# A change to a kernel

A Trainium2 kernel in raw Bass. Each change is traced through the code before it is run; then its result is given, and at the end why.

## The inputs

The reference program's inputs, by name, type and shape:

~~~text
x: float32 [16, 256, 256]
ctx_1024: float32 [16, 120, 256]
mask_BxS2_bk1: bool [16, 120]
L0_attn_ln1_g: float32 [256]
L0_attn_ln1_b: float32 [256]
L0_attn_ln2_g: float32 [256]
L0_attn_ln2_b: float32 [256]
L0_attn_time_decay: float32 [256]
L0_attn_time_first: float32 [256]
L0_attn_tmk: float32 [1, 1, 256]
L0_attn_tmv: float32 [1, 1, 256]
L0_attn_tmr: float32 [1, 1, 256]
L0_attn_Wk: float32 [256, 256]
L0_attn_Wv: float32 [256, 256]
L0_attn_Wr: float32 [256, 256]
L0_attn_Wo: float32 [256, 256]
L0_attn_f_tmk: float32 [1, 1, 256]
L0_attn_f_tmr: float32 [1, 1, 256]
L0_attn_fWk: float32 [1024, 256]
L0_attn_fWr: float32 [256, 256]
L0_attn_fWv: float32 [256, 1024]
L0_xattn_Wq: float32 [256, 256]
L0_xattn_Wk: float32 [256, 256]
L0_xattn_Wv: float32 [256, 256]
L0_xattn_Wo: float32 [256, 256]
L0_ffn_W_in: float32 [256, 1024]
L0_ffn_b_in: float32 [1024]
L0_ffn_W_out: float32 [1024, 256]
L0_ffn_b_out: float32 [256]
~~~

## The kernel

This version passes the check below. Parts that the changes do not touch are left out, as marked.

~~~python
from contextlib import ExitStack
import concourse.bass as bass
from concourse import mybir
ALU = mybir.AluOpType
ACT = mybir.ActivationFunctionType
AX = mybir.AxisListType
F32 = mybir.dt.float32
BF16 = mybir.dt.bfloat16
F32R = mybir.dt.float32r
I32 = mybir.dt.int32
P = 128
B, T, C = 16, 256, 256
S2 = 120
H, HD = 16, 16
HID = 1024
N = B * T
NT = N // P
# ... lines 18 to 20 left out
G = B // GB
CC = C // P
HC = HID // P
# ... lines 24 to 28 left out
def wait(eng, sem, g, per=1, k=0, back=0):
# ... lines 30 to 49 left out
class Memory:
    def __init__(self, nc, stack, whole=None, side="left"):
        self.nc, self.stack, self.whole, self.side = nc, stack, whole or stack, side
    def sb(self, name, shape, dt=F32):
        return self.stack.enter_context(self.nc.sbuf_tensor(name, list(shape), dt, side=self.side))
    def ps(self, name, shape=(P, 512), dt=F32):
        return self.stack.enter_context(self.nc.psum_tensor(name, list(shape), dt))
    def sem(self, name):
        return self.whole.enter_context(self.nc.semaphore(name))
# ... lines 59 to 74 left out
def refine(chain, dve, rstd, t, v):
    chain.link(dve.tensor_tensor(t, rstd, rstd, ALU.mult))
    chain.link(dve.tensor_tensor(t, t, v, ALU.mult))
    chain.link(dve.tensor_scalar(t, t, -0.5, 1.5, ALU.mult, ALU.add))
    chain.link(dve.tensor_tensor(rstd, rstd, t, ALU.mult))
def variance(chain, dve, stats, msum, var, vpe, t):
    chain.link(dve.tensor_tensor(msum, stats[:, :, 1], stats[:, :, 4], ALU.add))
    chain.link(dve.tensor_tensor(t, stats[:, :, 1], stats[:, :, 4], ALU.subtract))
    chain.link(dve.tensor_tensor(var, stats[:, :, 2], stats[:, :, 5], ALU.add))
    chain.link(dve.scalar_tensor_tensor(t, t, 0.25, t, ALU.mult, ALU.mult))
    chain.link(dve.scalar_tensor_tensor(var, var, 1.0 / C, t, ALU.mult, ALU.add))
    chain.link(dve.tensor_scalar(vpe, var, EPS, None, ALU.add))
# ... lines 87 to 99 left out
ROWS = HD * len(TERMS)
MASK_ROW = ROWS
MASKED = 1e30
LOADS = 4
STORES = 2
PIECES = 4
# ... lines 106 to 108 left out
def prepare_pass(nc, shared, dram):
    with ExitStack() as stack:
        m = Memory(nc, stack, shared["whole"])
# ... lines 112 to 115 left out
        ctx = m.sb("s_ctx", [S2, B, C])
# ... lines 117 to 119 left out
        values = m.sb("s_values", [S2, B, C])
# ... lines 121 to 125 left out
        mask_in = m.sb("s_mask_in", [B, S2], mybir.dt.uint8)
        mask_add = m.sb("s_mask_add", [B, S2], BF16)
        ps_c, ps_k, ps_v = ([m.ps(f"s_ps_{n}{i}") for i in range(2)] for n in "ckv")
        s = {n: m.sem("s_" + n) for n in """par_in w_in mask_in mask_add ident ctx_tr ctx_t k k1
            k_rest k2 k3 v v_out stored stats w_raw_in w_o1_in others w_hi w_lo exp_decay decay rows rows_set""".split()}
# ... lines 131 to 141 left out
        with nc.Block() as block:
            @block.sync
            def _(sp):
                x_tiles = dram["x"].rearrange("(n p) c -> p n c", p=P)
                contexts = dram["ctx"].rearrange("b s c -> s b c")
                def load_context(n):
                    some = slice(n * B // STORES, (n + 1) * B // STORES)
                    sp.dma_start(ctx[:, some, :], contexts[:, some, :]).then_inc(ctx_in[n], 16)
                def load_x(n):
                    some = slice(n * NT // LOADS, (n + 1) * NT // LOADS)
                    sp.dma_start(xs[:, some, :], x_tiles[:, some, :]).then_inc(x_in[n], 16)
# ... lines 153 to 167 left out
                for n in range(PIECES):
                    seqs = slice(n * B // PIECES, (n + 1) * B // PIECES)
                    done = (n + 1) * G // PIECES
                    sp.wait_ge(s["v_out"], done)
                    sp.dma_start(dram["values"][:, seqs, :], values[:, seqs, :]).then_inc(s["stored"], 16)
                    for part, ready in enumerate(("k1", "k2", "k3")):
                        sp.wait_ge(s[ready], done)
# ... lines 175 to 179 left out
            def _(pool):
# ... lines 181 to 184 left out
                pool.memset(decay_row[:], 0.0).then_inc(s["rows"], 1)
                pool.wait_ge(s["decay"], 1)
                pool.wait_ge(s["rows"], 1)
                for c in range(CC):
                    two = slice(c * GB, (c + 1) * GB)
                    pool.tensor_scalar(decay_row[:, two, :], decay_row[:, two, :], decay[:, c:c + 1], None, ALU.add).then_inc(s["rows"], 1)
                pool.wait_ge(s["rows"], 1 + CC)
                pool.memset(decay_row[:, :, 0:1], NEG_HUGE).then_inc(s["rows_set"], 1)
                for product in range(PRODUCED):
                    for c in range(CC):
                        for n, (parts, factor) in enumerate(((w_now, par[:, TMK + product, c:c + 1]), (w_before, others[:, product, c:c + 1]))):
                            pool.wait_ge(s["w_hi"], (product * CC + c) * 2 + n + 1)
                            pool.tensor_scalar(scaled[:], w_raw[:, product, c, :], factor, None, ALU.mult).then_inc(s["rows_set"], 1)
                            pool.wait_ge(s["rows_set"], (product * CC + c) * 2 + n + 2)
                            pool.tensor_tensor(parts[1][:, product, c, :], scaled[:], parts[0][:, product, c, :].bitcast(F32),
                                               ALU.subtract).then_inc(s["w_lo"], 1)
                            pool.wait_ge(s["w_lo"], (product * CC + c) * 2 + n + 1)
            @block.scalar
            def _(act):
                act.wait_ge(s["par_in"], 16)
                act.activation(rise[:], par[:, DECAY, :], ACT.Exp).then_inc(s["exp_decay"], 1)
                def high_parts(product):
                    if product == 0:
                        act.wait_ge(s["w_raw_in"], 16 * PRODUCED)
                        act.wait_ge(s["others"], 1)
                    for c in range(CC):
                        for parts, factor in ((w_now, par[:, TMK + product, c:c + 1]), (w_before, others[:, product, c:c + 1])):
                            act.activation(parts[0][:, product, c, :], w_raw[:, product, c, :], ACT.Copy, scale=factor).then_inc(s["w_hi"], 1)
# ... lines 213 to 216 left out
                def step(g, i):
# ... lines 218 to 222 left out
                    act.activation(values[:, bass.ds(g * GB, GB), :], ps_v[i][0:S2, :].rearrange("s (b c) -> s b c", b=GB),
# ... lines 224 to 235 left out
            def _(dve):
                dve.wait_ge(s["mask_in"], 16)
                dve.tensor_scalar(mask_add[:], mask_in[:], -1.0, MASKED, ALU.add, ALU.mult).then_inc(s["mask_add"], 1)
                dve.wait_ge(s["par_in"], 16)
                dve.tensor_scalar(others[:], par[:, TMK:TMK + PRODUCED, :], -1.0, 1.0, ALU.mult, ALU.add).then_inc(s["others"], 1)
# ... lines 241 to 246 left out
                def step(g, i):
                    wait(dve, s["k1"], g)
                    wait(dve, s["k3"], g, back=2)
                    dve.tensor_tensor(by_sequence(k_rest[i][:]), by_sequence(chunks(ps_k[i])), keys(0, g), ALU.subtract).then_inc(s["k_rest"], 1)
# ... lines 251 to 254 left out
                    dve.tensor_tensor(keys(2, g), by_sequence(k_rest[i][:]), keys(1, g), ALU.subtract).then_inc(s["k3"], 1)
                def factors():
# ... lines 257 to 264 left out
                    chain.link(dve.tensor_scalar(vpe_y, var_y, EPS, None, ALU.add))
# ... lines 266 to 346 left out
FACTOR_STEPS = 14
def factors(pool, stats, small, part, factor, root):
    a, z = FACTORS_OF[part % 2]
    msum, var, vpe, t, rstd, shift = (small[:, i, a:z] for i in (0, 1, 2, 3, 7, 8))
    done = part * FACTOR_STEPS
    def link(ins):
        nonlocal done
        done += 1
        ins.then_inc(factor, 1)
        pool.wait_ge(factor, done)
    link(pool.tensor_tensor(msum, stats[:, a:z, 1], stats[:, a:z, 4], ALU.add))
    link(pool.tensor_tensor(t, stats[:, a:z, 1], stats[:, a:z, 4], ALU.subtract))
    link(pool.tensor_tensor(var, stats[:, a:z, 2], stats[:, a:z, 5], ALU.add))
# ... lines 360 to 362 left out
    link(pool.tensor_tensor(var, var, t, ALU.add))
    link(pool.tensor_scalar(vpe, var, EPS, None, ALU.add))
# ... lines 365 to 367 left out
    link(pool.tensor_scalar(t, t, -0.5, 1.5, ALU.mult, ALU.add))
# ... lines 369 to 371 left out
def inverse_root(act, small, part, factor, root):
# ... lines 373 to 376 left out
    act.activation(small[:, 7, a:z], small[:, 4, a:z], ACT.Exp, scale=-0.5).then_inc(root, 1)
def mixes_pass(nc, shared, dram):
    with ExitStack() as stack:
        m = Memory(nc, stack, shared["whole"])
# ... lines 381 to 400 left out
        def whole(buf):
# ... lines 402 to 425 left out
        with nc.Block() as block:
            @block.sync
            def _(sp):
# ... lines 429 to 434 left out
                for raw, name in zip(shared["p_raw"], ("W_in_t", "W_out")):
                    sp.dma_start(raw[:], dram[name].rearrange("(h p) c -> p h c", p=P)).then_inc(cs["next_in"], 16)
# ... lines 437 to 440 left out
            def _(pool):
# ... lines 442 to 450 left out
                def low_weights(n, raw, parts):
                    pool.wait_ge(cs["w_hi"], n)
                    pool.tensor_tensor(parts[1][:], raw, parts[0][:].bitcast(F32), ALU.subtract).then_inc(cs["w_lo"], 1)
                def difference(g):
                    for c in range(CC):
                        wait(pool, cs["xn"], g, CC, c)
                        wait(pool, cs["mixed"], g, 2 * CC, 2 * CC - 1, back=1)
                        pool.tensor_tensor(pair(diff, c), c_xn[:, c, :, 1:T + 1], c_xn[:, c, :, 0:T], ALU.subtract).then_inc(cs["diff"], 1)
                def step(g):
                    for half in range(2):
                        pool.tensor_tensor(two(xs, g, half), two(xs, g, half), two(x1s, g, half), ALU.add).then_inc(cs["sum"], 1)
# ... lines 462 to 480 left out
            def _(act):
                def skipped(n):
                    act.activation(x1s[:, n:n + 1, :], xs[:, n:n + 1, :], ACT.Identity, bias=shift[:, n:n + 1],
                                   scale=rstd[:, n:n + 1]).then_inc(s["y"], 1)
                def normalised(g, j):
# ... lines 486 to 488 left out
                    act.activation(yhat[:, j:j + 1, :], xs[:, n:n + 1, :], ACT.Identity, bias=shift_y[:, n:n + 1],
                                   scale=rstd_y[:, n:n + 1]).then_inc(s["yhat"], 1)
# ... lines 491 to 494 left out
                def affine(g, i):
                    for c in range(CC):
                        wait(act, s["transposed"], g, CC, c)
                        wait(act, s["lo"], g, back=1)
                        act.activation(xn[:, c], ps_t[:, c, :].rearrange("p (b t) -> p b t", b=GB), ACT.Identity,
                                       bias=par[:, LN1_B, c:c + 1], scale=par[:, LN1_G, c:c + 1]).then_inc(s["xn"], 1)
# ... lines 501 to 503 left out
                def step(g, i):
# ... lines 505 to 510 left out
                    for c in range(CC):
                        two = slice(c * GB, (c + 1) * GB)
                        act.activation(at(e_new)[:, two, :], delta[:, two, :], ACT.Relu, bias=decay[:, c:c + 1],
                                       scale=-1.0).then_inc(s["new"], 1)
                    wait(act, s["new"], g, CC + 1, CC - 1)
                    act.activation(at(e_new), at(e_new), ACT.Exp, scale=-1.0).then_inc(s["new"], 1)
                    for c in range(CC):
                        two = slice(c * GB, (c + 1) * GB)
                        act.activation(at(e_old)[:, two, :], delta[:, two, :], ACT.Relu, bias=rise[:, c:c + 1]).then_inc(s["arg_old"], 1)
                    wait(act, s["arg_old"], g, CC, CC - 1)
                    act.activation(at(e_old), at(e_old), ACT.Exp, scale=-1.0).then_inc(s["old"], 1)
# ... lines 522 to 535 left out
                    act.activation(gate[:], gate[:], ACT.Exp, bias=GATE_LOG, scale=-1.0).then_inc(s["gate"], 1)
# ... lines 537 to 541 left out
                    act.activation(den[:], den[:], ACT.Exp, scale=-1.0).then_inc(s["rden"], 1)
                def root(part):
                    inverse_root(act, p_small if part == 2 else small, part, cs["factor"], cs["root"])
                def high_weights(raw, parts, came):
                    act.wait_ge(cs[came], 16)
                    act.activation(parts[0][:], raw, ACT.Copy).then_inc(cs["w_hi"], 1)
                def channel_normalise(g):
                    for j in range(GT):
# ... lines 550 to 552 left out
                        act.activation(yhat[:, j:j + 1, :], x1s[:, one, :], ACT.Identity, bias=c_shift[:, one],
                                       scale=c_rstd[:, one]).then_inc(cs["xhat"], 1)
                def project_normalise():
                    for j in range(GT):
                        if j == 0:
                            wait(act, cs["transposed"], G - 1, CC, CC - 1)
                        act.activation(yhat[:, j:j + 1, :], xs[:, j:j + 1, :], ACT.Identity, bias=p_small[:, 8, j:j + 1],
                                       scale=p_small[:, 7, j:j + 1]).then_inc(cs["xhat"], 1)
                def channel_affine(g):
                    for c in range(CC):
                        wait(act, cs["transposed"], g, CC, c)
                        wait(act, cs["mixed"], g, 2 * CC, 2 * CC - 1, back=1)
                        act.activation(c_xn[:, c, :, 1:T + 1], bank(ps_t, c), ACT.Identity, bias=col(LN2_B, c),
                                       scale=col(LN2_G, c)).then_inc(cs["xn"], 1)
# ... lines 567 to 572 left out
                def channel_step(g):
# ... lines 574 to 588 left out
                    for half in range(2):
                        wait(act, cs["r"], g, 2, half)
                        wait(act, cs["x"], g, 2, half, back=1)
                        act.activation(gated[:, half, :], ps_r[:, half, :], ACT.Tanh, scale=0.5).then_inc(cs["th"], 1)
# ... lines 593 to 624 left out
            def _(dve):
                def low_part(g, i):
                    wait(dve, s["hi"], g)
                    wait(dve, s["r"], g, CC, CC - 1, back=2)
                    dve.tensor_tensor(x_lo[i][:, :, :, 1:T + 1], xn[:], x_hi[i][:, :, :, 1:T + 1].bitcast(F32),
                                      ALU.subtract).then_inc(s["lo"], 1)
                def exponents(g):
                    wait(dve, s["k"], g, CC, CC - 1)
                    dve.tensor_tensor_scan(whole(top), whole(decay_row), ps_k[:].rearrange("p c t -> p (c t)"), NEG_HUGE,
                                           ALU.add, ALU.max).then_inc(s["top"], 1)
                    wait(dve, s["top"], g)
                    wait(dve, s["arg_old"], g, CC, CC - 1, back=1)
                    dve.tensor_tensor(later(delta), sequences(ps_k)[:, :, 1:T], top[:, :, 0:T - 1], ALU.subtract).then_inc(s["delta"], 1)
                    wait(dve, s["delta"], g)
                    for c in range(CC):
                        two = slice(c * GB, (c + 1) * GB)
                        dve.tensor_scalar(later(ratio)[:, two, :], later(delta)[:, two, :], par[:, FIRST, c:c + 1], LOG_RATIO,
                                          ALU.add, ALU.min).then_inc(s["limit"], 1)
# ... lines 643 to 651 left out
                def denominator(g):
                    wait(dve, s["old"], g)
                    dve.tensor_tensor_scan(whole(den_s), whole(e_old), whole(e_new), 0.0, ALU.mult, ALU.add).then_inc(s["den_s"], 1)
                def sums(g):
                    wait(dve, s["ratio"], g)
                    wait(dve, s["den_s"], g)
                    dve.tensor_tensor(den[:], before(den_s), ratio[:], ALU.add).then_inc(s["den_a"], 1)
                    wait(dve, s["ev"], g)
                    dve.tensor_tensor_scan(whole(num_s), whole(e_old), whole(ev), 0.0, ALU.mult, ALU.add).then_inc(s["num_s"], 1)
# ... lines 661 to 663 left out
                    dve.scalar_tensor_tensor(den[:], gate[:], 1.0, den[:], ALU.add, ALU.mult).then_inc(s["den"], 1)
                    wait(dve, s["rv"], g)
                    wait(dve, s["num_s"], g)
                    dve.tensor_tensor(num[:], num[:], before(num_s), ALU.add).then_inc(s["num"], 1)
                def residual(g):
# ... lines 669 to 671 left out
                    dve.tensor_tensor(x1s[:, four, :], x1s[:, four, :], ps_t[:].rearrange("p k (o c) -> p (k o) c", o=2),
                                      ALU.add).then_inc(s["x1"], 1)
# ... lines 674 to 692 left out
                def mix(g, buf, factor):
                    for c in range(CC):
                        wait(dve, cs["diff"], g, CC, c)
                        dve.scalar_tensor_tensor(pair(buf, c), pair(diff, c), col(factor, c), c_xn[:, c, :, 0:T],
                                                 ALU.mult, ALU.add).then_inc(cs["mixed"], 1)
                def low_mixed(g):
                    for c in range(CC):
                        wait(dve, cs["k_hi"], g, CC, c)
                        wait_mixed_key(dve, g, c)
                        dve.tensor_tensor(k_parts[1][:, c, :], xk[:, c, :], k_parts[0][:, c, :].bitcast(F32),
                                          ALU.subtract).then_inc(cs["k_lo"], 1)
                def mix_both(g):
                    for c in range(CC):
# ... lines 706 to 709 left out
                        for buf, factor in ((xk, F_TMK), (xr, F_TMR)):
                            dve.scalar_tensor_tensor(pair(buf, c), pair(diff, c), col(factor, c), c_xn[:, c, :, 0:T],
                                                     ALU.mult, ALU.add).then_inc(cs["mixed"], 1)
                def finish(g):
                    for half in range(2):
                        wait(dve, cs["out"], g, 2, half)
                        wait(dve, cs["th"], g, 2, half)
                        dve.scalar_tensor_tensor(gated[:, half, :], gated[:, half, :], 1.0, ps_v[:, half, :],
                                                 ALU.add, ALU.mult).then_inc(cs["gated"], 1)
                    for half in range(2):
                        wait(dve, cs["gated"], g, 2, half)
                        wait(dve, cs["sum"], g, 2, half)
                        dve.scalar_tensor_tensor(two(xs, g, half), halves(gated[:, half, :]), 0.5, two(xs, g, half),
                                                 ALU.mult, ALU.add).then_inc(cs["x"], 1)
# ... lines 724 to 727 left out
                def channel_step(g):
                    if within(g - 1):
                        finish(g - 1)
                    for k in range(HC + 1):
# ... lines 732 to 734 left out
                        if k > 0:
                            wait(dve, cs["hi"], g, HC, k - 1)
                            wait(dve, cs["square"], g, HC, k - 1)
                            dve.tensor_tensor(squares[1][:, k - 1, :], square[:, (k - 1) % 4, :],
                                              squares[0][:, k - 1, :].bitcast(F32), ALU.subtract).then_inc(cs["lo"], 1)
# ... lines 740 to 753 left out
            def _(pe):
# ... lines 755 to 762 left out
                def project(i, product, bank, done):
                    for co in range(CC):
                        terms = [(w[part_w][:, product, k, co * P:(co + 1) * P], x[i][:, k, :, at:at + T])
# ... lines 766 to 769 left out
                        last.then_inc(s[done], 1)
# ... lines 771 to 774 left out
                def values(g, i):
# ... lines 776 to 793 left out
                def step(g, i):
                    values(g, i)
# ... lines 796 to 829 left out
                def by_token(g, products, ps, done, chunks):
                    for j in range(GT):
# ... lines 832 to 834 left out
                                                 weight[:, k, :], start=(n == 0 and k == 0),
                                                 stop=(n == len(products) - 1 and k == chunks - 1))
                        if j % 2:
                            last.then_inc(cs[done], 1)
                def channel_step(g):
                    hidden_units(g)
                    wait(pe, cs["mixed"], g, 2 * CC, 2 * CC - 1)
                    wait(pe, cs["th"], g, 2, 1, back=1)
                    if first_of_channel(g):
                        wait(pe, s["arg_gate"], G - 1)
                        pe.wait_ge(cs["wr_in"], 16)
                    by_token(g, [(xr, w_r)], ps_r, "r", CC)
                    channel_transposes(g + 1)
                    if first_of_channel(g):
                        pe.wait_ge(cs["w_lo"], 2)
                        wait(pe, s["rv"], G - 1)
                    wait(pe, cs["lo"], g, HC, HC - 1)
                    wait(pe, cs["gated"], g, 2, 1, back=1)
                    by_token(g, [(squares[x_part], w_v[w_part]) for w_part, x_part in PRODUCTS], ps_v, "out", HC)
                transposes(0)
                pe.wait_ge(s["zeros"], 4)
                keys(0, 0)
                transposes(1)
                pairs(pe, step, G, first=3, last=3)
                wait(pe, s["delta"], G - 1)
                pe.wait_ge(cs["w_lo"], 1)
                groups(pe, channel_step, 1)
MAGIC = 1.5 * 2.0 ** 23
X_LEVELS, W_LEVELS = 32767.0, 127.0
LOADED = 16 * (2 * PARTS + 1)
# ... lines 865 to 870 stand in the diff
    first = 0
    for part in range(PARTS):
        copies = PARTS - part
        rows = slice(first * HD, (first + copies) * HD)
        sp.dma_start(q_pack[rows, :, :], dram["q_parts"][part, b].rearrange("(d o h) t -> d o (h t)", o=1, d=HD)
                     .to_broadcast([HD, copies, H * T])).then_inc(came, 16)
        sp.dma_start(k_pack[rows, :, :], dram["k_parts"][0:copies, b].rearrange("r (d h) s -> d r (h s)", d=HD)).then_inc(came, 16)
        first += copies
    sp.dma_start(k_pack[MASK_ROW:MASK_ROW + 1, :, :], dram["mask_add"][bass.ds(b, 1), :]
                 .rearrange("b (o s) -> b o s", o=1).to_broadcast([1, H, S2])).then_inc(came, 16)
def diagonal(v_block):
    flat = v_block[:].rearrange("s h w -> s (h w)")
    return bass.AP(flat.tensor, flat.offset, [list(flat.ap[0]), [4 * HD, H // 2], [3 * HD, 2], [1, HD]])
def project_pass(nc, shared, dram):
    with ExitStack() as stack:
        m = Memory(nc, stack, shared["whole"])
        chain, start = shared["chain"], shared["chain"].n
        xs, ident, stats, values = (shared[n] for n in ("xs", "ident", "stats", "values"))
        q_pack, k_pack, v_block, w_o = (shared[n] for n in ("q_pack", "k_pack", "v_block", "w_o"))
        ident_b, ones_block, top_parts = (shared[n] for n in ("ident_b", "ones_block", "top_parts"))
        w_in, w_out, in_back, out_back = (shared[n] for n in ("w_in", "w_out", "in_back", "out_back"))
        w_q, raw, ints, x_t, q_parts, q_rest, xhat = (shared["p_" + n] for n in "wq raw ints x_t q_parts q_rest xhat".split())
        largest = m.sb("p_largest", [P, HC])
        scale = [m.sb(f"p_scale{i}", [P, HC]) for i in range(2)]
        small = shared["p_small"]
        rstd, shift = small[:, 7, :], small[:, 8, :]
        ps_t = [m.ps(f"p_ps_t{c}") for c in range(CC)]
        ps_q = [[m.ps(f"p_ps_q{i}{c}") for c in range(CC)] for i in range(2)]
        ps_w = [m.ps(f"p_ps_w{c}", [P, HID], BF16) for c in range(CC)]
        s = {n: m.sem("p_" + n) for n in """xhat transposed x_t0 x_t1 q q1 q_rest q2 q3
            out0 out1 ones const ident scaled product ints turned attention_in rows_in""".split()}
        shared["q_stored"] = [s["out0"], s["out1"]]
        def sequences(buf):
            return buf.rearrange("p (b t) -> p b t", b=GB)
        with nc.Block() as block:
            @block.sync
            def _(sp):
                def step(g, i):
                    for part, q_done in enumerate(("q1", "q2", "q3")):
                        wait(sp, s[q_done], g, CC, CC - 1)
                        sp.dma_start(dram["q_parts"][part, g * GB:(g + 1) * GB].rearrange("b (c p) t -> p (b c) t", p=P),
                                     q_parts[i][:, part].rearrange("p b c t -> p (b c) t")).then_inc(s[f"out{i}"], 16)
                sp.dma_start(values[:, 0:VALUES_BEFORE, :], dram["values"][:, 0:VALUES_BEFORE, :]).then_inc(s["attention_in"], 16)
                sp.dma_start(w_o[:], dram["xWo"].rearrange("(k p) n -> p k n", p=P)).then_inc(s["attention_in"], 16)
                for g in range(G):
# ... lines 916 to 929 stand in the diff
            def wait_stored(eng, g, i):
                if not isinstance(g, int) or g >= 2:
                    eng.wait_ge(s[f"out{i}"], (g - i) * (16 * PARTS // 2))
# ... lines 933 to 943 stand in the diff
                for i in range(2):
                    pool.memset(v_block[i][:], 0.0).then_inc(s["const"], 1)
                pool.wait_ge(s["const"], 5)
                pool.affine_select(out=ident_b[:], in_=ident_b[:], compare_op=ALU.not_equal, fill=1.0, base=0,
                                   pattern=[[-1, P]], channel_multiplier=1).then_inc(s["ident"], 1)
                for e in range(2):
# ... lines 950 to 959 stand in the diff
                    for j in range(GT):
                        one = bass.ds(g * GT + j, 1)
                        if j == 0:
                            wait(act, s["transposed"], g, CC, CC - 1, back=2)
                        act.activation(xhat[:, j:j + 1, :], xs[:, one, :], ACT.Identity, bias=shift[:, one],
                                       scale=rstd[:, one]).then_inc(s["xhat"], 1)
                def first_chunk(g, i):
                    wait(act, s["transposed"], g, CC, 0, back=1)
                    wait(act, s["q"], g, CC, CC - 1, back=2)
                    act.activation(x_t[i][:, 0, :], ps_t[0][:], ACT.Copy).then_inc(s["x_t0"], 1)
                def step(g, i):
                    if within(g + 1):
                        first_chunk(g + 1, 1 - i)
                    if within(g + 2):
                        if isinstance(g, int) and g == 2:
                            act.wait_ge(shared["factor"], 4 * FACTOR_STEPS)
                        normalise(g + 2)
                    wait_stored(act, g, i)
                    for c in range(CC):
                        wait(act, s["q"], g, CC, c)
                        act.activation(q_parts[i][:, 0, :, c, :], sequences(ps_q[i][c][:]), ACT.Copy).then_inc(s["q1"], 1)
                    for c in range(CC):
                        wait(act, s["q_rest"], g, CC, c)
                        act.activation(q_parts[i][:, 1, :, c, :], sequences(q_rest[:, c]), ACT.Copy).then_inc(s["q2"], 1)
                normalise(1)
                inverse_root(act, small, 3, shared["factor"], shared["root"])
                pairs(act, step, G, first=3, last=3)
            @block.vector
            def _(dve):
                chain.on(dve)
                def scales(i, back):
                    chain.link(dve.tensor_reduce(largest[:], raw[i][:], AX.X, ALU.max, apply_absolute_value=True))
                    chain.link(dve.tensor_scalar(largest[:], largest[:], 1e-8, None, ALU.max))
                    chain.link(dve.tensor_scalar(back[:], largest[:], 1.0 / W_LEVELS, None, ALU.mult))
                    chain.link(dve.reciprocal(scale[i][:], largest[:]))
                    dve.tensor_scalar(scale[i][:], scale[i][:], W_LEVELS, None, ALU.mult).then_inc(s["scaled"], 1)
# ... lines 996 to 999 left out
                def step(g, i):
                    if within(g + 1):
                        second_chunk(g + 1, 1 - i)
                    for c in range(CC):
                        wait(dve, s["q1"], g, CC, c)
                        wait(dve, s["q3"], g, CC, c, back=1)
                        dve.tensor_tensor(sequences(q_rest[:, c]), sequences(ps_q[i][c][:]), q_parts[i][:, 0, :, c, :], ALU.subtract).then_inc(s["q_rest"], 1)
                    wait_stored(dve, g, i)
                    for c in range(CC):
                        wait(dve, s["q2"], g, CC, c)
                        wait(dve, s["q_rest"], g, CC, c)
                        dve.tensor_tensor(q_parts[i][:, 2, :, c, :], sequences(q_rest[:, c]), q_parts[i][:, 1, :, c, :], ALU.subtract).then_inc(s["q3"], 1)
                for g in range(3):
                    step(g, g % 2)
                    if g < 2:
                        scales(g, (in_back, out_back)[g])
                with dve.Fori(2, G // 2) as pair:
                    step(pair * 2 - 1, 1)
                    step(pair * 2, 0)
                step(G - 1, 1)
                for c in range(CC):
                    dve.wait_ge(s["turned"], c + 1)
                    dve.tensor_copy(w_in[:, c, :], ps_w[c][:])
            @block.tensor
            def _(pe):
                def transposes(g):
                    for c in range(CC):
                        wait(pe, s[f"x_t{c}"], g, back=2)
                        for j in range(GT):
                            if c == 0:
                                wait(pe, s["xhat"], g, GT, j, back=1)
                            last = pe.transpose(ps_t[c][:, j * P:(j + 1) * P], xhat[:, j, c * P:(c + 1) * P], ident[:])
                        last.then_inc(s["transposed"], 1)
                def step(g, i):
                    if within(g + 1) and not (isinstance(g, int) and g == 0):
                        transposes(g + 1)
                    for c in range(CC):
                        wait(pe, s[f"x_t{c}"], g, back=1)
                    for co in range(CC):
                        wait(pe, s["q_rest"], g, CC, co, back=2)
                        for k in range(CC):
                            last = pe.matmul(ps_q[i][co][:], w_q[:, k, co * P:(co + 1) * P], x_t[i][:, k, :],
                                             start=(k == 0), stop=(k == CC - 1))
                        last.then_inc(s["q"], 1)
                    if isinstance(g, int) and g == 0:
# ... lines 1045 to 1051 stand in the diff
                    last.then_inc(s["turned"], 1)
PAIRS = H // 2
OCTETS = 2
QUADS = H // 4
TILES = T // P
SCORES = TILES * QUADS
SLOTS = 2 * HD
def heads_of_pair(p):
    octet, q = p // 4, p % 4
    return [8 * octet + 4 * (q % 2) + q // 2 + 2 * j for j in range(2)]
def attention_pass(nc, shared, dram):
    with ExitStack() as stack:
        m = Memory(nc, stack, shared["whole"])
        xs, stats, values, x_max, x_min = (shared[n] for n in ("xs", "stats", "values", "x_max", "x_min"))
        q_pack, k_pack, v_block, w_o = (shared[n] for n in ("q_pack", "k_pack", "v_block", "w_o"))
        ident_b, ones_block, top_parts = (shared[n] for n in ("ident_b", "ones_block", "top_parts"))
        top = m.sb("a_top", [P, TILES, H])
        top_rest = m.sb("a_top_rest", [P, TILES, H])
        top_t = m.sb("a_top_t", [PARTS * H, T], BF16)
        probs = m.sb("a_probs", [S2, PAIRS, 2 * T])
        rsum = m.sb("a_rsum", [P, OCTETS, T])
        heads = [m.sb(f"a_heads{i}", [P, OCTETS, T]) for i in range(2)]
        ps_s, ps_p = ([m.ps(f"a_ps_{n}{i}") for i in range(2)] for n in "sp")
        ps_a = [m.ps(f"a_ps_a{o}", [P, 2, T]) for o in range(OCTETS)]
        ps_m, ps_top = m.ps("a_ps_m", [P, TILES, C]), m.ps("a_ps_top")
        top_bank = ps_top[:].bitcast(BF16)
        s = {n: m.sem("a_" + n) for n in """values_in top_in v_block
            scores top top_split top_tr top_t logits probs sums ln rsum heads wo x""".split()}
        rows_in = [m.sem(f"a_rows_in{i}") for i in range(SLOTTED)]
        def part_of_top(part):
            return top_parts[:, :, part * H:(part + 1) * H]
        with nc.Block() as block:
            @block.sync
            def _(sp):
                def load(b):
                    wait(sp, s["logits"], b, PAIRS, PAIRS - 1, back=SLOTTED)
                    load_rows(sp, dram, q_pack[b % SLOTTED], k_pack[b % SLOTTED], b, rows_in[b % SLOTTED])
# ... lines 1089 to 1102 stand in the diff
                if b >= LOADED_BEFORE:
                    eng.wait_ge(rows_in[b % SLOTTED], (b // SLOTTED + (b % SLOTTED >= LOADED_BEFORE)) * LOADED)
# ... lines 1105 to 1112 stand in the diff
                for b in range(B):
                    expand(b, b % 2)
            @block.scalar
            def _(act):
                def sums_inverse(b, o):
                    wait(act, s["sums"], b, OCTETS, o)
                    wait(act, s["heads"], b, OCTETS, o, back=1)
                    act.activation(rsum[:, o, :], ps_a[o][:, 1, :], ACT.Ln).then_inc(s["ln"], 1)
                    wait(act, s["ln"], b, OCTETS, o)
                    act.activation(rsum[:, o, :], rsum[:, o, :], ACT.Exp, scale=-1.0).then_inc(s["rsum"], 1)
                def step(b, i):
                    for p in range(PAIRS):
                        wait(act, s["logits"], b, PAIRS, p)
                        wait(act, s["sums"], b, OCTETS, p // 4, back=1)
                        act.activation(probs[:, p, :], ps_p[p % 2][0:S2, :], ACT.Exp, scale=HD ** -0.5).then_inc(s["probs"], 1)
                        if p == 1 and within(b - 1, B):
                            sums_inverse(b - 1, 1)
                        if p == 5:
                            sums_inverse(b, 0)
                act.preload_act_table_set("natural_log_exp_and_others")
                for b in range(B):
                    step(b, b % 2)
                sums_inverse(B - 1, 1)
            @block.vector
            def _(dve):
                def maxima(b, n):
                    wait(dve, s["scores"], b, SCORES, n)
                    if n == 0:
                        wait(dve, s["top_split"], b, 4, 3, back=1)
                    quad, tile = n // TILES, n % TILES
                    dve.tensor_reduce(top[:, tile, quad * 4:quad * 4 + 4],
                                      ps_s[n % 2][:, 0:4 * S2].rearrange("p (h s) -> p h s", h=4), AX.X, ALU.max,
                                      negate=True).then_inc(s["top"], 1)
                def split(b):
# ... lines 1147 to 1151 left out
                    dve.tensor_tensor(top_rest[:], top[:], part_of_top(0), ALU.subtract).then_inc(s["top_split"], 1)
# ... lines 1153 to 1155 left out
                    dve.tensor_tensor(part_of_top(2), top_rest[:], part_of_top(1), ALU.subtract).then_inc(s["top_split"], 1)
                def rows_of_maxima(b):
                    wait(dve, s["top_tr"], b)
                    wait(dve, s["top_in"], b, 16, 15, back=1)
                    dve.tensor_copy(top_t[:], top_bank[0:PARTS * H, 0:T]).then_inc(s["top_t"], 1)
# ... lines 1161 to 1164 left out
                def residual(b):
                    wait(dve, s["wo"], b)
                    for t in range(TILES):
                        one = bass.ds(b * TILES + t, 1)
                        dve.tensor_tensor_reduce(xs[:, one, :], xs[:, one, :], ps_m[:, t:t + 1, :], 1.0, NEG_HUGE, ALU.add, ALU.max,
# ... lines 1170 to 1179 left out
                def step(b, i):
                    ahead = within(b + 2, B)
                    for n in range(SCORES):
                        if ahead:
                            maxima(b + 2, n)
                        if n == 1:
                            if within(b + 1, B):
                                rows_of_maxima(b + 1)
                            if within(b - 2, B):
                                residual(b - 2)
                        if n == 2 and within(b - 2, B):
                            moments(b - 2)
                        if n == 3 and within(b - 1, B):
                            normalise(b - 1, 1 - i, 1)
                        if n == 6 and within(b - 2, B):
# ... lines 1195 to 1204 left out
                for b in range(B):
                    step(b, b % 2)
                residual(B - 2)
                normalise(B - 1, (B - 1) % 2, 1)
                for b in (B - 2, B - 1):
                    if b == B - 1:
# ... lines 1211 to 1214 left out
            def _(pe):
                def scores(b, n):
                    quad, tile = n // TILES, n % TILES
                    i = b % SLOTTED
# ... lines 1219 to 1224 left out
                    for j in range(4):
                        h = 4 * quad + j
                        last = pe.matmul(ps_s[n % 2][:, j * S2:(j + 1) * S2], q_pack[i][0:Q_ROWS, h, tile * P:(tile + 1) * P],
                                         k_pack[i][0:Q_ROWS, h, :], start=True, stop=True)
                    last.then_inc(s["scores"], 1)
                def logits(b, p):
                    i = b % SLOTTED
# ... lines 1232 to 1237 left out
                    for j, h in enumerate(heads_of_pair(p)):
                        last = pe.matmul(ps_p[p % 2][0:S2, j * T:(j + 1) * T], k_pack[i][0:ALL_ROWS, h, :],
                                         q_pack[i][0:ALL_ROWS, h, :], start=True, stop=True)
# ... lines 1241 to 1269 left out
                def step(b, i):
                    ahead, behind = within(b + 2, B), within(b - 1, B)
                    for p in range(PAIRS):
# ... lines 1273 to 1275 left out
                        if p == 1:
                            if within(b + 1, B):
# ... lines 1278 to 1289 left out
                for b in range(B):
                    step(b, b % 2)
                weigh(B - 1, (B - 1) % 2, 1)
                output(B - 1, (B - 1) % 2)
def column_in_all_rows(pe, column, ident, bank, ready, done):
    pe.wait_ge(ready, 1)
    pe.transpose(bank[:, 0:P], column.to_broadcast([P, P]), ident[:]).then_inc(done, 1)
def hidden_pass(nc, shared, dram):
    with ExitStack() as stack:
        m = Memory(nc, stack, shared["whole"])
# ... lines 1300 to 1308 left out
        one_largest, all_largest, x_scale, x_back = (m.sb(f"h_{n}", [P, 1]) for n in ("one", "all", "scale", "xback"))
# ... lines 1310 to 1316 left out
        with nc.Block() as block:
            @block.sync
            def _(sp):
                sp.dma_start(b_in[:], dram["b_in"]).then_inc(s["b_in"], 16)
                sp.dma_start(bias[:], dram["b_out"].to_broadcast([P, C])).then_inc(s["bias"], 16)
            @block.gpsimd
            def _(pool):
                pool.wait_ge(s["bias"], 16)
                pool.wait_ge(s["ready"], 1)
                def add_bias(g, i):
                    wait(pool, s["xhat"], g, GT, GT - 1)
                    four = xs[:, bass.ds(g * GT, GT), :]
                    pool.tensor_tensor(four, four, bias[:].rearrange("p (o c) -> p o c", o=1).to_broadcast([P, GT, C]), ALU.add)
                pairs(pool, add_bias, G)
            @block.scalar
            def _(act):
# ... lines 1333 to 1335 left out
                def take(g, i):
                    for c in range(CC):
                        wait(act, s["transposed"], g, CC, c)
                        wait(act, s["hid"], g, HC, HC - 1, back=2)
                        act.activation(hi[i][:, c, :], ps_t[i][c][:], ACT.Copy, bias=-MAGIC).then_inc(s["hi"], 1)
                def step(g, i):
                    for h in range(HC):
                        wait(act, s["hid"], g, HC, h)
                        act.activation(hidden[:, h, bass.ds(g * GN, GN)], ps_h[h % 4][:], ACT.Gelu, bias=b_in[:, h:h + 1],
                                       scale=back[:, h:h + 1]).then_inc(s["gelu"], 1)
# ... lines 1346 to 1350 left out
            def _(dve):
                chain.on(dve)
                norm_factors(chain, dve, stats, small)
                for end, x_end in enumerate((x_max, x_min)):
                    chain.link(dve.tensor_tensor(ends[:, end, :], x_end[:], rstd, ALU.mult))
                    chain.link(dve.tensor_tensor(ends[:, end, :], ends[:, end, :], shift, ALU.add))
# ... lines 1357 to 1365 left out
                def whole(g, i):
                    wait(dve, s["transposed"], g, CC, CC - 1, back=2)
                    for j in range(GT):
                        one = bass.ds(g * GT + j, 1)
                        dve.tensor_scalar(xhat[i][:, j:j + 1, :], xs[:, one, :], rstd[:, one], shift[:, one],
                                          ALU.mult, ALU.add).then_inc(s["xhat"], 1)
                    wait(dve, s["xhat"], g, GT, GT - 1)
                    dve.tensor_scalar(xhat[i][:], xhat[i][:], x_scale[:, 0:1], MAGIC, ALU.mult, ALU.add).then_inc(s["t"], 1)
                def rest(g, i):
                    for c in range(CC):
                        wait(dve, s["hi"], g, CC, c)
                        dve.scalar_tensor_tensor(lo[i][:, c, :], ps_t[i][c][:], MAGIC, hi[i][:, c, :],
                                                 ALU.subtract, ALU.subtract).then_inc(s["lo"], 1)
                def step(g, i):
                    for h in range(HC):
# ... lines 1381 to 1383 left out
                        if h == 5 and within(g + 2):
                            whole(g + 2, i)
# ... lines 1386 to 1389 left out
                whole(0, 0)
                whole(1, 1)
# ... lines 1392 to 1420 left out
PIECES_OF_FIRST = ((0, 1), (1, 2), (2, 4), (4, 8))
FIRST_ROUNDED_AT = (0, 1, 2, 3)
def output_pass(nc, shared, dram):
    with ExitStack() as stack:
        m = Memory(nc, stack, shared["whole"])
# ... lines 1426 to 1429 left out
        one_largest, all_largest, h_scale, h_back = (m.sb(f"o_{n}", [P, 1]) for n in ("one", "all", "scale", "hback"))
# ... lines 1431 to 1434 left out
        HALF_HC = HC // 2
# ... lines 1436 to 1446 left out
        with nc.Block() as block:
# ... lines 1448 to 1457 left out
            def _(act):
                act.wait_ge(s["ready"], 1)
                def rounded(g, n):
                    some = PIECES_OF_FIRST[n] if g == 0 else (n * HALF_HC, (n + 1) * HALF_HC)
                    act.activation(levels(g, *some), part(g, *some), ACT.Copy, scale=h_scale[:, 0:1]).then_inc(s["q"], 1)
                def step(g, i):
                    for h in range(ON_SCALAR):
# ... lines 1465 to 1468 left out
                        act.activation(hi[:, h, :], levels(g, h, h + 1), ACT.Copy, scale=out_back[:, h:h + 1]).then_inc(s["hi"], 1)
# ... lines 1470 to 1476 left out
            def _(dve):
# ... lines 1478 to 1485 left out
                def step(g, i):
                    for h in range(HC):
# ... lines 1488 to 1492 left out
                        dve.scalar_tensor_tensor(lo[:, h, :], levels(g, h, h + 1).rearrange("p o t -> p (o t)"), out_back[:, h:h + 1],
                                                 hi[:, h, :].bitcast(F32), ALU.mult, ALU.subtract).then_inc(s["lo"], 1)
# ... lines 1495 to 1502 left out
                def finish(g, i):
                    for k in range(2):
# ... lines 1505 to 1508 left out
                        dve.scalar_tensor_tensor(two(g, k), ps_o[i][k][:], h_back[:, 0:1], two(g, k),
                                                 ALU.mult, ALU.add).then_inc(s["x"], 1)
# ... lines 1511 to 1528 left out
def build(nc, dram):
    dram["q_parts"] = nc.dram_tensor("q_parts", [PARTS, B, C, T], BF16, kind="Internal").ap()
    dram["k_parts"] = nc.dram_tensor("k_parts", [PARTS, B, C, S2], BF16, kind="Internal").ap()
    dram["values"] = nc.dram_tensor("context_values", [S2, B, C], F32, kind="Internal").ap()
    dram["mask_add"] = nc.dram_tensor("mask_add", [B, S2], BF16, kind="Internal").ap()
    with ExitStack() as stack:
        m = Memory(nc, stack)
        shared = {
            "whole": stack,
# ... lines 1538 to 1545 left out
        with until_attended:
            with ExitStack() as early:
# ... lines 1548 to 1556 left out
                with ExitStack() as time_stack:
# ... lines 1558 to 1560 left out
                    with ExitStack() as until_stored:
                        shared["k_parts"] = Memory(nc, until_stored, side="right").sb("k_parts_all", [P, PARTS, B, CC, S2], BF16)
# ... lines 1563 to 1572 left out
            with ExitStack() as middle:
                m_middle = Memory(nc, middle)
                shared["values"] = m_middle.sb("values", [S2, B, C])
                shared["q_pack"] = [m_middle.sb(f"q_pack{i}", [P, H, T], BF16) for i in range(SLOTTED)]
                shared["k_pack"] = [m_middle.sb(f"k_pack{i}", [P, H, S2], BF16) for i in range(SLOTTED)]
                shared["v_block"] = [m_middle.sb(f"v_block{i}", [S2, H, 2 * HD]) for i in range(2)]
# ... lines 1579 to 1588 left out
def layout(inputs):
    import numpy as np
    a = {n: np.asarray(v) for n, v in inputs.items()}
    def by_dimension(w):
        return np.ascontiguousarray(w.T.reshape(C, H, HD).transpose(0, 2, 1).reshape(C, C))
# ... lines 1594 to 1615 left out
def kernel(**inputs):
# ... lines 1617 to 1620 left out
    dram = {n[3:]: nc.dram_tensor(n, v.shape, mybir.dt.from_np(v.dtype), kind="ExternalInput").ap() for n, v in arrays.items()}
    dram["out"] = nc.dram_tensor("out", (N, C), F32, kind="ExternalOutput").ap()
    build(nc, dram)
    result = run_bass_kernel_spmd(nc, [arrays], core_ids=[0])
    return result.results[0]["out"].reshape(B, T, C)
~~~

## The check

Each version is built for the chip and then run in the instruction-level simulator with its race detector on. The run must end, and the outputs must be finite and agree with the reference within bounds. A version can fail by a data race, a semaphore race, a deadlock, NaN or inf, wrong values, a read of memory that it has not written, or a refusal by the build. The simulator fills memory that was never written with NaN and refuses most reads of bytes that still belong to an earlier tile.

## Change 1, to the kernel above

~~~diff
--- before.py
+++ after.py
@@ -865,6 +865,8 @@
 SLOTTED = 5
 LOADED_BEFORE = 4
 VALUES_BEFORE = 4
+K_FILLS, Q_FILLS = 2, 4
+FILLS = K_FILLS + Q_FILLS
 Q_ROWS = MASK_ROW + 1
 ALL_ROWS = Q_ROWS + PARTS
 def load_rows(sp, dram, q_pack, k_pack, b, came):
@@ -916,14 +918,17 @@
                     step(g, g % 2)
                     if g == 1:
                         sp.wait_ge(s["out0"], 16 * PARTS)
-                        sp.wait_ge(s["ones"], 2 * SLOTTED)
+                        sp.wait_ge(s["ones"], FILLS)
                         load_rows(sp, dram, q_pack[0], k_pack[0], 0, s["rows_in"])
                     if g == 2:
+                        sp.wait_ge(s["ones"], 2 * FILLS)
                         load_rows(sp, dram, q_pack[1], k_pack[1], 1, s["rows_in"])
                     if g == 3:
                         sp.wait_ge(s["out1"], 16 * PARTS)
+                        sp.wait_ge(s["ones"], 3 * FILLS)
                         load_rows(sp, dram, q_pack[2], k_pack[2], 2, s["rows_in"])
                     if g == 4:
+                        sp.wait_ge(s["ones"], 4 * FILLS)
                         load_rows(sp, dram, q_pack[3], k_pack[3], 3, s["rows_in"])
                 sp.wait_ge(s["rows_in"], LOADED_BEFORE * LOADED)
                 sp.wait_ge(s["attention_in"], 2 * 16)
@@ -933,11 +938,14 @@
             @block.gpsimd
             def _(pool):
                 factors(pool, stats, small, 3, shared["factor"], shared["root"])
+                done = 0
                 for i in range(SLOTTED):
-                    pool.memset(k_pack[i][MASK_ROW:ALL_ROWS, :, :], 1.0).then_inc(s["ones"], 1)
-                    pool.wait_ge(s["ones"], 2 * i + 1)
-                    pool.memset(q_pack[i][MASK_ROW:MASK_ROW + 1, :, :], 1.0).then_inc(s["ones"], 1)
-                    pool.wait_ge(s["ones"], 2 * i + 2)
+                    rows = [k_pack[i][MASK_ROW:ALL_ROWS, n * H // K_FILLS:(n + 1) * H // K_FILLS, :] for n in range(K_FILLS)]
+                    rows += [q_pack[i][MASK_ROW:MASK_ROW + 1, n * H // Q_FILLS:(n + 1) * H // Q_FILLS, :] for n in range(Q_FILLS)]
+                    for some in rows:
+                        pool.memset(some, 1.0).then_inc(s["ones"], 1)
+                        done += 1
+                        pool.wait_ge(s["ones"], done)
                 pool.memset(ident_b[:], 0.0).then_inc(s["const"], 1)
                 pool.memset(ones_block[:], 0.0).then_inc(s["const"], 1)
                 pool.memset(top_parts[:], 0.0).then_inc(s["const"], 1)
@@ -950,10 +958,10 @@
                     pool.memset(ones_block[:, e, e * HD:(e + 1) * HD], 1.0)
                 for i, whole in enumerate((ints, w_out)):
                     pool.wait_ge(s["scaled"], i + 1)
-                    pool.tensor_tensor(raw[i][:], raw[i][:], scale[i][:].rearrange("p (h o) -> p h o", o=1).to_broadcast([P, HC, C]),
-                                       ALU.mult).then_inc(s["product"], 1)
-                    pool.wait_ge(s["product"], i + 1)
-                    pool.tensor_scalar(whole[:], raw[i][:], MAGIC, MAGIC, ALU.add, ALU.subtract).then_inc(s["ints"], 1)
+                    for h in range(HC):
+                        pool.tensor_scalar(raw[i][:, h, :], raw[i][:, h, :], scale[i][:, h:h + 1], None, ALU.mult).then_inc(s["product"], 1)
+                        pool.wait_ge(s["product"], i * HC + h + 1)
+                        pool.tensor_scalar(whole[:, h, :], raw[i][:, h, :], MAGIC, MAGIC, ALU.add, ALU.subtract).then_inc(s["ints"], 1)
             @block.scalar
             def _(act):
                 def normalise(g):
@@ -1045,7 +1053,7 @@
                         transposes(1)
                 pairs(pe, step, G, first=3)
                 pe.wait_ge(s["ident"], 1)
-                pe.wait_ge(s["ints"], 1)
+                pe.wait_ge(s["ints"], HC)
                 for c in range(CC):
                     for h in range(HC):
                         last = pe.transpose(ps_w[c][:, h * P:(h + 1) * P], ints[:, h, c * P:(c + 1) * P], ident_b[:])
@@ -1089,14 +1097,18 @@
                 def maxima_rows(b):
                     wait(sp, s["top_t"], b)
                     sp.dma_start(q_pack[b % SLOTTED][Q_ROWS:Q_ROWS + PARTS, :, :], top_t[:]).then_inc(s["top_in"], 16)
+                def more_values(n):
+                    some = slice((n + 1) * VALUES_BEFORE, (n + 2) * VALUES_BEFORE)
+                    sp.dma_start(values[:, some, :], dram["values"][:, some, :]).then_inc(s["values_in"], 16)
+                maxima_rows(0)
                 for stored in shared["q_stored"]:
                     sp.wait_ge(stored, 16 * PARTS * G // 2)
                 load(LOADED_BEFORE)
-                sp.dma_start(values[:, VALUES_BEFORE:B, :], dram["values"][:, VALUES_BEFORE:B, :]).then_inc(s["values_in"], 16)
-                maxima_rows(0)
                 for b in range(B):
                     if b + 1 < B:
                         maxima_rows(b + 1)
+                    if b < B // VALUES_BEFORE - 1:
+                        more_values(b)
                     if b >= 1 and b + LOADED_BEFORE < B:
                         load(b + LOADED_BEFORE)
             def wait_loaded(eng, b):
@@ -1105,8 +1117,8 @@
             @block.gpsimd
             def _(pool):
                 def expand(b, i):
-                    if b == VALUES_BEFORE:
-                        pool.wait_ge(s["values_in"], 16)
+                    if b % VALUES_BEFORE == 0 and b > 0:
+                        pool.wait_ge(s["values_in"], 16 * (b // VALUES_BEFORE))
                     wait(pool, s["sums"], b, OCTETS, OCTETS - 1, back=2)
                     pool.tensor_copy(diagonal(v_block[i]), values[:, bass.ds(b, 1), :]
                                      .rearrange("s o (p e d) -> s (o p) e d", e=2, d=HD)).then_inc(s["v_block"], 1)
~~~

### Trace

1. Diff, in order.
 - Constants `K_FILLS, Q_FILLS = 2, 4`, `FILLS = 6`.
 - Project pass, SP: waits on `s["ones"]` become 6, 12, 18, 24 before the loads of slots 0 to 3; it was 10 once.
 - Project pass, Pool fills: one k memset per slot becomes two over 8 heads each, one q memset becomes four over 4 heads each, with a running `done`.
 - Pool rounding: one broadcast `tensor_tensor` becomes HC = 8 `tensor_scalar` products per matrix on `raw[i]`, each followed by its own rounding into `whole`. Semaphores `product` and `ints` are involved.
 - PE: `ints` wait 1 becomes HC.
 - Attention pass, SP: `maxima_rows(0)` moves ahead of the `q_stored` waits and `load(4)`; the single `values` load of sequences 4 to 15 becomes three loads of 4 on `s["values_in"]`.
 - Pool `expand`: waits of 16, 32, 48 at b = 4, 8, 12.

2. Fill slices. For k, n = 0 gives heads 0:8 and n = 1 gives 8:16. For q, the slices are 0:4, 4:8, 8:12, 12:16. All 16 heads are covered on the same partitions as before, `MASK_ROW:ALL_ROWS` and `MASK_ROW:MASK_ROW + 1`. `done` runs 1..6 for slot 0, 7..12 for slot 1, and reaches 30 after slot 4. Each memset is followed by `pool.wait_ge(s["ones"], done)`, so no later increment can stand in for an earlier one.

3. Does a load meet an unfinished fill? `load_rows` overwrites row `MASK_ROW` of `k_pack`. At g == 1 slot 0 needs 6, at g == 2 slot 1 needs 12, at g == 3 slot 2 needs 18, at g == 4 slot 3 needs 24: each is exactly the end of that slot's fills. Slot 4 is loaded only in the attention pass, and Pool waits for 30 before it goes on to the constants. The fills precede Pool's first `s["scaled"]` wait, so no new cycle with SP arises.

4. Rounding. `raw[i][:, h, :]` is [128, 256] with a [128, 1] scalar `scale[i][:, h:h + 1]`, both SBUF, which Pool can reach. It gives the product the broadcast gave. For i = 0, h = 0 the wait is 1; h = 7 waits 8; i = 1, h = 0 waits 9; the last waits 16. The rounding reads only the slice whose product was just awaited. `scaled` comes after the reduction that reads `raw[i]`, and `scales(1)` touches `scale[1]` and `largest`, not `scale[0]`.

5. PE transposes read all of `ints`, that is h = 0..7 for i = 0. The eight roundings into `ints` raise the semaphore to 8, and those into `w_out` come later from the same strict FIFO queue. The wait of HC = 8 matches. DVE waits for `turned` only at its end and has issued both `scales` by g = 1, so there is no cycle.

6. Moved `maxima_rows(0)`. It waits for `top_t` of sequence 0, which depends on scores over slot 0, loaded in the project pass. `wait_loaded` blocks only for b >= 4. Could the early part need slot 4? Steps work two sequences ahead, so scores of sequence 4 belong to step 2, and `load(4)` comes straight after `maxima_rows(0)` with `q_stored` waits on stores already issued. No hang appears here.

7. The move also lets logits of sequence 0, and then the write of `probs`, run ahead of the `q_stored` waits. Whether `p_q_parts` shares bytes with attention buffers depends on allocation lines left out, so this stays undecided and carries no weight.

8. The three value loads. `more_values(0)` fills sequences 4:8, `(1)` fills 8:12, `(2)` fills 12:16; `B // VALUES_BEFORE - 1` is 3, so coverage is whole. All three do `.then_inc(s["values_in"], 16)`.
 Pool at b = 4 does `pool.wait_ge(s["values_in"], 16 * (b // VALUES_BEFORE))`, which is 16. Is load 0 certain to have supplied all 16?

9. Order of issue on SP: `maxima_rows(1)`, `more_values(0)`, `maxima_rows(2)`, `more_values(1)`, `load(5)`, `maxima_rows(3)`, `more_values(2)`, `load(6)`. Between loads 0 and 1 stands only `wait(sp, s["top_t"], 2)`. That is met by DVE's `rows_of_maxima(2)` in step 1, a chain of scores, maxima and splits that never touches `values_in`. `load(5)` adds a wait for logits of sequence 0, again not `values_in`. `load(6)` needs logits of sequence 1.
 The sole consumer of `values_in` printed is Pool at b = 4, after `wait(pool, s["sums"], b, OCTETS, OCTETS - 1, back=2)`, hence after the sums of sequence 2. Those come after step 1, so nothing makes load 1 wait for load 0. Load 2 is likewise issued without any wait on loads 0 or 1.

10. Does queue order help? The Trainium skill's page "DMA: Bandwidth & Descriptors" states that completion is not FIFO per issuing engine and that two in-flight DMAs sharing one semaphore let a wait pass before the earlier has landed. With 120 partitions outermost on both sides, k is 15, so the sequencer posts 1 at once for each load. Load 0 could stand at 15 with one engine's data missing while load 1's immediate 1 brings the count to 16. The 16 wait can thus be met by different increments; the 32 wait has the same defect between loads 1 and 2.

11. Comparison with the other streams. `rows_in` in the attention pass is a list of one semaphore per slot. `top_in` is shared, but DVE waits for the previous count with `back=1` before writing the next `top_t`. `out0` and `out1` are refilled only after `wait_stored` sees the full count. The old `values_in` had one load. `values_in` now lacks either closure.

12. Weighing. Fill counts, rounding counts and the PE wait hold up; the order against `q_stored` is undecidable from printed lines. The fault found is the wait for 16 on `values_in` with as many as three loads outstanding. It is a missing order rather than a likely stale value, since load 0 will normally have landed long before. A race detector should report it as a wait that mixed increments can satisfy, probably ahead of any data effect on `values`. The forecast is a semaphore race.

Verdict before the run: it fails with a semaphore race (chance of passing: 12 in 100).

### Result

The version failed with a semaphore race.

~~~text
SemaphoreRace: Pool (I-4398) waits for semaphore $211 a_values_in >= 16, which can be met by SP (I-4270) (incremented it to 16) and also by SP (I-4284) (incremented it to 48): on hardware the wait may pass after either.
~~~

## Trying a fix

Steps 8 to 11 found this fault: Pool's wait for `a_values_in` >= 16 is the one at b = 4, I-4270 is load 0 and I-4284, reaching 48, is load 2. Each load after the first must wait on SP for the earlier ones' full count.

~~~diff
--- before.py
+++ after.py
@@ -1099,4 +1099,6 @@
                     sp.dma_start(q_pack[b % SLOTTED][Q_ROWS:Q_ROWS + PARTS, :, :], top_t[:]).then_inc(s["top_in"], 16)
                 def more_values(n):
+                    if n > 0:
+                        sp.wait_ge(s["values_in"], 16 * n)
                     some = slice((n + 1) * VALUES_BEFORE, (n + 2) * VALUES_BEFORE)
                     sp.dma_start(values[:, some, :], dram["values"][:, some, :]).then_inc(s["values_in"], 16)
~~~

Load 1 now follows the full 16 and load 2 the full 32, so every later increment comes after those that Pool's waits for 16 and 32 count. The loads wait for nothing from Pool here, so no cycle arises, and no semaphore is added. The remaining risk is a second fault behind the first, such as the bytes shared across the moved `maxima_rows(0)`; the run reached sequence 4 without one, which makes it unlikely. Chance of passing: 88 in 100.

The patched version passed the check.

The pass confirms that, in the simulator, both waits added on SP settle the counts; it was not run on a chip. The patch cures the fault: loads 1 and 2 each follow the full count of those before. "must wait on SP" is too strong: a wait on Pool at b = 4 for the total of the three loads, 48, in place of 16, would also do. "The loads wait for nothing from Pool here" is not shown by the printed lines: SP issues them after waits on `top_t`, and DVE's later steps also wait for results that can depend on Pool's first sequences. No cycle arises because each added wait is for loads that SP has already issued. Given up are the overlap of the three loads and SP's freedom to issue later rows while it waits.

## Why change 1 failed

By the Trainium skill's page "DMA: Bandwidth & Descriptors", a count filled by early completions of a later DMA does not prove that the earlier one has landed. Before the change a single values load and its own full wait protected the read.

The skill reports stale partitions on trn2 from such sharing. Whether this kernel would read stale values was not run.

The trace in hindsight. The forecast was right. Steps 9 and 10 decided it. Step 9 has two slips: Pool waits on `values_in` at b = 8 and 12 as well as at b = 4, and in `expand` that wait stands before the wait on `sums` with `back=2`, not after it, so at b = 4 only the copy that reads `values` is held to the sums of sequence 2. Neither slip changes the finding, since no wait orders the loads in either case. The wait for 32 at b = 8 had the same defect; the patched version keeps that wait and issues load 2 only after loads 0 and 1 have landed. Step 7 rested on left-out allocation lines. The patched version keeps `maxima_rows(0)` ahead of the `q_stored` waits, so the check raises no objection to that move, which settles nothing about a chip. The fills and the per-`h` rounding also stand in the patched version.

To carry over. When one DMA load is split into several on the same semaphore, check for each wait for a partial count that every increment it does not count is ordered after that wait or after all the increments it counts, or give each load its own semaphore; otherwise only the total of all the loads that can be in flight by then proves that they have landed.
